# Rebalancing the last tiles: tile 14's transposes moved to the vector engine, layer order chosen per step, and a separate pipelined tail for the final tile's MLP

A Trainium2 kernel in raw Bass, reviewed for correctness before it was run.

## The reference

~~~python
import numpy as np
import jax
import jax.numpy as jnp
def _softmax(x, axis=-1):
    return jax.nn.softmax(x, axis=axis)
def _gelu(x):
    return jax.nn.gelu(x, approximate=True)
def _silu(x):
    return jax.nn.silu(x)
def _sigmoid(x):
    return jax.nn.sigmoid(x)
def _layernorm(x, axis=-1, eps=1e-05):
    m = jnp.mean(x, axis=axis, keepdims=True)
    v = jnp.var(x, axis=axis, keepdims=True)
    return (x - m) / jnp.sqrt(v + eps)
def _scatter_add(tgt, idx, src, axis=0):
    return tgt.at[idx].add(src)
def _segment_sum(src, seg, n):
    return jax.ops.segment_sum(src, seg, n)
kernel_name = 'mk_dlrm_tower_d1_rec_r8_5cd529'
def setup_inputs(seed: int=0):
    np.random.seed(seed)
    _w = jnp.asarray
    def _rec_inputs():
        import jax
        import jax.numpy as jnp
        _tk = jax.random.key(seed)
        ids = jnp.stack([jax.random.randint(jax.random.fold_in(_tk, 200 + f), (2048,), 0, v, jnp.int32) for f, v in enumerate([12500, 1250, 1250, 12500, 125000, 1250, 1250, 12500, 12500, 12500, 1000, 12500, 12500, 1000, 1250, 12500, 1250, 1000, 1250, 1000, 1250, 1000, 1250, 1000, 1000, 1250])], axis=1)
        tbl_0 = 0.05 * jax.random.normal(jax.random.fold_in(_tk, 500 + 0), (12500, 128), jnp.float32)
        tbl_1 = 0.05 * jax.random.normal(jax.random.fold_in(_tk, 500 + 1), (1250, 128), jnp.float32)
        tbl_2 = 0.05 * jax.random.normal(jax.random.fold_in(_tk, 500 + 2), (1250, 128), jnp.float32)
        tbl_3 = 0.05 * jax.random.normal(jax.random.fold_in(_tk, 500 + 3), (12500, 128), jnp.float32)
        tbl_4 = 0.05 * jax.random.normal(jax.random.fold_in(_tk, 500 + 4), (125000, 128), jnp.float32)
        tbl_5 = 0.05 * jax.random.normal(jax.random.fold_in(_tk, 500 + 5), (1250, 128), jnp.float32)
        tbl_6 = 0.05 * jax.random.normal(jax.random.fold_in(_tk, 500 + 6), (1250, 128), jnp.float32)
        tbl_7 = 0.05 * jax.random.normal(jax.random.fold_in(_tk, 500 + 7), (12500, 128), jnp.float32)
        tbl_8 = 0.05 * jax.random.normal(jax.random.fold_in(_tk, 500 + 8), (12500, 128), jnp.float32)
        tbl_9 = 0.05 * jax.random.normal(jax.random.fold_in(_tk, 500 + 9), (12500, 128), jnp.float32)
        tbl_10 = 0.05 * jax.random.normal(jax.random.fold_in(_tk, 500 + 10), (1000, 128), jnp.float32)
        tbl_11 = 0.05 * jax.random.normal(jax.random.fold_in(_tk, 500 + 11), (12500, 128), jnp.float32)
        tbl_12 = 0.05 * jax.random.normal(jax.random.fold_in(_tk, 500 + 12), (12500, 128), jnp.float32)
        tbl_13 = 0.05 * jax.random.normal(jax.random.fold_in(_tk, 500 + 13), (1000, 128), jnp.float32)
        tbl_14 = 0.05 * jax.random.normal(jax.random.fold_in(_tk, 500 + 14), (1250, 128), jnp.float32)
        tbl_15 = 0.05 * jax.random.normal(jax.random.fold_in(_tk, 500 + 15), (12500, 128), jnp.float32)
        tbl_16 = 0.05 * jax.random.normal(jax.random.fold_in(_tk, 500 + 16), (1250, 128), jnp.float32)
        tbl_17 = 0.05 * jax.random.normal(jax.random.fold_in(_tk, 500 + 17), (1000, 128), jnp.float32)
        tbl_18 = 0.05 * jax.random.normal(jax.random.fold_in(_tk, 500 + 18), (1250, 128), jnp.float32)
        tbl_19 = 0.05 * jax.random.normal(jax.random.fold_in(_tk, 500 + 19), (1000, 128), jnp.float32)
        tbl_20 = 0.05 * jax.random.normal(jax.random.fold_in(_tk, 500 + 20), (1250, 128), jnp.float32)
        tbl_21 = 0.05 * jax.random.normal(jax.random.fold_in(_tk, 500 + 21), (1000, 128), jnp.float32)
        tbl_22 = 0.05 * jax.random.normal(jax.random.fold_in(_tk, 500 + 22), (1250, 128), jnp.float32)
        tbl_23 = 0.05 * jax.random.normal(jax.random.fold_in(_tk, 500 + 23), (1000, 128), jnp.float32)
        tbl_24 = 0.05 * jax.random.normal(jax.random.fold_in(_tk, 500 + 24), (1000, 128), jnp.float32)
        tbl_25 = 0.05 * jax.random.normal(jax.random.fold_in(_tk, 500 + 25), (1250, 128), jnp.float32)
        _rk = jax.random.fold_in(_tk, 7)
        r_dense_features = -0.000520686 + 1.00062 * jax.random.normal(jax.random.fold_in(_rk, 101), (2048, 128), jnp.float32)
        W_top1 = 0.0405887 * jax.random.normal(jax.random.fold_in(_tk, 801), (607, 512), jnp.float32)
        W_top2 = 0.0441942 * jax.random.normal(jax.random.fold_in(_tk, 802), (512, 256), jnp.float32)
        W_top3 = 0.0625 * jax.random.normal(jax.random.fold_in(_tk, 803), (256, 1), jnp.float32)
        b_top1 = jnp.zeros((512,), jnp.float32)
        b_top2 = jnp.zeros((256,), jnp.float32)
        return (r_dense_features, ids, tbl_0, tbl_1, tbl_2, tbl_3, tbl_4, tbl_5, tbl_6, tbl_7, tbl_8, tbl_9, tbl_10, tbl_11, tbl_12, tbl_13, tbl_14, tbl_15, tbl_16, tbl_17, tbl_18, tbl_19, tbl_20, tbl_21, tbl_22, tbl_23, tbl_24, tbl_25, W_top1, b_top1, W_top2, b_top2, W_top3)
    r_dense_features, ids, tbl_0, tbl_1, tbl_2, tbl_3, tbl_4, tbl_5, tbl_6, tbl_7, tbl_8, tbl_9, tbl_10, tbl_11, tbl_12, tbl_13, tbl_14, tbl_15, tbl_16, tbl_17, tbl_18, tbl_19, tbl_20, tbl_21, tbl_22, tbl_23, tbl_24, tbl_25, W_top1, b_top1, W_top2, b_top2, W_top3 = _rec_inputs()
    def _L0_rec_setup():
        import jax, jax.numpy as jnp
        import numpy as np
        F = 26
        key = jax.random.key(seed)
        k1, k2 = jax.random.split(key)
        B, D = (2048, 128)
        dense_features = jax.random.normal(k1, (B, D), dtype=jnp.float32)
        sparse_features = jax.random.normal(k2, (B, F, D), dtype=jnp.float32)
        return {'dense_features': dense_features, 'sparse_features': sparse_features}
    _L0_rec_all = _L0_rec_setup()
    _L0_rec_in = {k: v for k, v in _L0_rec_all.items() if k in ()}
    del _L0_rec_all
    return {'r_dense_features': r_dense_features, 'ids': ids, 'tbl_0': tbl_0, 'tbl_1': tbl_1, 'tbl_2': tbl_2, 'tbl_3': tbl_3, 'tbl_4': tbl_4, 'tbl_5': tbl_5, 'tbl_6': tbl_6, 'tbl_7': tbl_7, 'tbl_8': tbl_8, 'tbl_9': tbl_9, 'tbl_10': tbl_10, 'tbl_11': tbl_11, 'tbl_12': tbl_12, 'tbl_13': tbl_13, 'tbl_14': tbl_14, 'tbl_15': tbl_15, 'tbl_16': tbl_16, 'tbl_17': tbl_17, 'tbl_18': tbl_18, 'tbl_19': tbl_19, 'tbl_20': tbl_20, 'tbl_21': tbl_21, 'tbl_22': tbl_22, 'tbl_23': tbl_23, 'tbl_24': tbl_24, 'tbl_25': tbl_25, 'W_top1': W_top1, 'b_top1': b_top1, 'W_top2': W_top2, 'b_top2': b_top2, 'W_top3': W_top3}
def reference(r_dense_features, ids, tbl_0, tbl_1, tbl_2, tbl_3, tbl_4, tbl_5, tbl_6, tbl_7, tbl_8, tbl_9, tbl_10, tbl_11, tbl_12, tbl_13, tbl_14, tbl_15, tbl_16, tbl_17, tbl_18, tbl_19, tbl_20, tbl_21, tbl_22, tbl_23, tbl_24, tbl_25, W_top1, b_top1, W_top2, b_top2, W_top3):
    import jax
    import jax.numpy as jnp
    def _L0_rec_ref(dense_features, sparse_features):
        import jax, jax.numpy as jnp
        import numpy as np
        F = 26
        B, D = dense_features.shape
        combined = jnp.concatenate((dense_features[:, None, :], sparse_features), axis=1)
        interactions = jnp.einsum('bfd,bgd->bfg', combined, combined)
        iu, ju = jnp.triu_indices(F + 1, k=1)
        interactions_flat = interactions[:, iu, ju]
        return jnp.concatenate((dense_features, interactions_flat), axis=1)
    e = jnp.stack([tbl_0[ids[:, 0]], tbl_1[ids[:, 1]], tbl_2[ids[:, 2]], tbl_3[ids[:, 3]], tbl_4[ids[:, 4]], tbl_5[ids[:, 5]], tbl_6[ids[:, 6]], tbl_7[ids[:, 7]], tbl_8[ids[:, 8]], tbl_9[ids[:, 9]], tbl_10[ids[:, 10]], tbl_11[ids[:, 11]], tbl_12[ids[:, 12]], tbl_13[ids[:, 13]], tbl_14[ids[:, 14]], tbl_15[ids[:, 15]], tbl_16[ids[:, 16]], tbl_17[ids[:, 17]], tbl_18[ids[:, 18]], tbl_19[ids[:, 19]], tbl_20[ids[:, 20]], tbl_21[ids[:, 21]], tbl_22[ids[:, 22]], tbl_23[ids[:, 23]], tbl_24[ids[:, 24]], tbl_25[ids[:, 25]]], axis=1)
    z = _L0_rec_ref(r_dense_features, e)
    z = z.reshape(z.shape[0], -1)
    h = jnp.concatenate([z, r_dense_features], axis=1)
    h = jnp.maximum(h @ W_top1 + b_top1, 0.0)
    h = jnp.maximum(h @ W_top2 + b_top2, 0.0)
    y = h @ W_top3
    return y
_drawn_inputs = setup_inputs
def setup_inputs(seed=0):
    import zlib
    import numpy as np
    out = dict(_drawn_inputs(seed))
    spreads = {'b_top1': (0.0, 0.1), 'b_top2': (0.0, 0.1)}
    factors = {}
    for name, (base, spread) in spreads.items():
        noise = np.random.default_rng([zlib.crc32(name.encode()), seed]).standard_normal(out[name].shape)
        drawn = base * np.exp(spread * noise) if base else spread * noise
        out[name] = jnp.asarray(drawn.astype(out[name].dtype))
    for name, factor in factors.items():
        out[name] = (out[name] * factor).astype(out[name].dtype)
    return out
~~~

## The kernel before

This version passed the check below.

~~~python
import numpy as np
import concourse.bass as bass
from concourse import mybir
from contextlib import ExitStack
F32 = mybir.dt.float32
F32R = mybir.dt.float32r
I32 = mybir.dt.int32
ALU = mybir.AluOpType
ACT = mybir.ActivationFunctionType
P = 128
D = 128
BATCH = 2048
TILES = BATCH // P
JT = 4
BLOCKS = TILES // JT
BS = JT * P
N_TABLES = 26
SMALL = (10, 13, 17, 19, 21, 23, 24)
LARGE = tuple(f for f in range(N_TABLES) if f not in SMALL)
SMALL_ROWS = 1000
CH = 8
CP = SMALL_ROWS // CH
NS, NG = len(SMALL), len(LARGE)
FIXED = 1 + NS
SLOTS = FIXED + NG
ORDER = (0,) + tuple(1 + f for f in SMALL) + tuple(1 + f for f in LARGE)
W = 32
GS = 4
GROUPS = P // GS
BANK = 512
GB = 4
BUF_BANKS = 2
BUF_GROUPS = GB * BUF_BANKS
BUFS = GROUPS // BUF_GROUPS
PAIRS = SLOTS * (SLOTS - 1) // 2
DELTAS = PAIRS // SLOTS
XW = SLOTS + DELTAS
PC = 3
PR = PAIRS // PC
H1, H2 = 512, 256
N1, N2 = H1 // P, H2 // P
VT = 15
TB = 4
TURNS = [(i, min(TB, NG - i)) for i in range(VT, NG, TB)]
TURNS_ALL = [(i, min(TB, NG - i)) for i in range(0, NG, TB)]
NT = len(TURNS)
NT_ALL = len(TURNS_ALL)
LOOKS = max(NT - 1, 1)
BEFORE_PAIRS = 7
EVEN = (NS + 1) // 2
VC = 6
ODD = NS // 2
FIRST_ALL = 14
def turns_of(tile):
    return TURNS if tile < FIRST_ALL else TURNS_ALL
def uses(j):
    return j * (NT + 1)
def last_uses(t):
    return sum(len(turns_of(tile)) for tile in range(TILES - JT + 1, t + 1))
START_USES = EVEN + NT_ALL
BLOCK_USES = uses(JT)
LOOP_USES = START_USES + BLOCK_USES * (BLOCKS - 1)
def tower_program(nc, gather_ids, small_ids, dense_cols, dense_rows, small_tables, large_tables,
                  w_pairs, w_dense, w_dense2, w2, w3, b1, b2, y):
    ctx = ExitStack()
    with ctx:
        def sb(name, shape, dt=F32):
            return ctx.enter_context(nc.sbuf_tensor(name, shape, dt))
        def sem(name):
            return ctx.enter_context(nc.semaphore(name))
        rows = [sb(f"rows{i}", [P, NG, D]) for i in range(2)]
        feats = [sb(f"feats{i}", [P, P * W]) for i in range(2)]
        fixed = sb("fixed", [P, FIXED, 2 * BS])
        onehot = [sb(f"onehot{i}", [CP, CH, BS], F32R) for i in range(2)]
        table_hi = sb("table_hi", [CP, NS, CH * D], F32R)
        table_lo = sb("table_lo", [CP, NS, CH * D], F32R)
        wanted = [sb(f"wanted{i}", [CP, BS], I32) for i in range(2)]
        row_no_i = sb("row_no_i", [CP, CH], I32)
        row_no = sb("row_no", [CP, CH])
        minus_row_no = sb("minus_row_no", [CP, CH])
        one = sb("one", [CP, 1])
        ids = [sb(f"ids{i}", [P, NG], I32) for i in range(JT)]
        ident = sb("ident", [P, P])
        diag = sb("diag", [P, SLOTS * GROUPS])
        table = sb("table", [P, W * XW])
        pairs = sb("pairs", [P, PAIRS])
        pairs_t = sb("pairs_t", [PR, PC * P])
        dense = [sb(f"dense{i}", [P, P]) for i in range(JT)]
        w1_sb = sb("w1_sb", [P, (PC + 1) * H1])
        w2_sb = sb("w2_sb", [P, N1 * H2])
        w3_sb = sb("w3_sb", [P, N2])
        b1_sb = sb("b1_sb", [P, N1])
        b2_sb = sb("b2_sb", [P, N2])
        h1 = sb("h1", [P, N1 * P])
        h2 = sb("h2", [P, N2 * P])
        y_sb = sb("y_sb", [1, 2 * P])
        turn = [ctx.enter_context(nc.psum_tensor(f"turn{i}", [P, BANK], F32)) for i in range(2)]
        prod = [ctx.enter_context(nc.psum_tensor(f"prod{i}", [P, BUF_BANKS * BANK], F32)) for i in range(2)]
        mlp_a = ctx.enter_context(nc.psum_tensor("mlp_a", [P, BANK], F32))
        mlp_b = ctx.enter_context(nc.psum_tensor("mlp_b", [P, BANK], F32))
        ids_in = [sem(f"ids_in{i}") for i in range(JT)]
        gather_begun = sem("gather_begun")
        gathered_v = [sem(f"gathered_v{i}") for i in range(2)]
        gathered_t = [sem(f"gathered_t{i}") for i in range(2)]
        turned_v = sem("turned_v")
        wanted_in = [sem(f"wanted_in{i}") for i in range(2)]
        raw_in = [sem(f"raw_in{k}") for k in range(NS)]
        dense_cols_in = sem("dense_cols_in")
        dense_in = [sem(f"dense_in{i}") for i in range(JT)]
        w_dense_in = sem("w_dense_in")
        w_in = sem("w_in")
        w1_ready = sem("w1_ready")
        ident_zero = sem("ident_zero")
        ident_ready = sem("ident_ready")
        row_no_made = sem("row_no_made")
        row_no_ready = sem("row_no_ready")
        pads_ready = sem("pads_ready")
        hi_ready = sem("hi_ready")
        lo_ready = sem("lo_ready")
        onehot_begun = sem("onehot_begun")
        distance_made = sem("distance_made")
        onehot_rest_ready = sem("onehot_rest_ready")
        onehot_ready = sem("onehot_ready")
        turn_full = sem("turn_full")
        turn_read = sem("turn_read")
        look_full = sem("look_full")
        look_read = sem("look_read")
        fixed_placed = sem("fixed_placed")
        prod_full = sem("prod_full")
        prod_read = sem("prod_read")
        table_made = sem("table_made")
        table_wrapped = sem("table_wrapped")
        pairs_ready = sem("pairs_ready")
        pairs_turned = sem("pairs_turned")
        pairs_t_ready = sem("pairs_t_ready")
        l1_full = sem("l1_full")
        h1_ready = sem("h1_ready")
        l2_full = sem("l2_full")
        h2_ready = sem("h2_ready")
        l3_full = sem("l3_full")
        y_ready = sem("y_ready")
        y_stored = sem("y_stored")
        def feats_by_slot(i):
            return feats[i][:, :].rearrange("d (b w) -> d w b", w=W)
        block = ctx.enter_context(nc.Block())
        @block.sync
        def _(sp):
            def load_wanted(blk, k):
                v = NS * blk + k
                if not (isinstance(v, int) and v < 2):
                    sp.wait_ge(onehot_ready, v if k == 0 else v - 1)
                    made = v - 1 if k == 0 else v - 2
                    if isinstance(made, int) and 1 <= made < NS:
                        sp.wait_ge(onehot_rest_ready, made)
                sp.dma_start(wanted[k % 2][:, :], small_ids[bass.ds(blk, 1), k, :].broadcast_to([CP, BS]))\
                    .then_inc(wanted_in[k % 2], 16)
            def store_result(t, j):
                sp.wait_ge(y_ready, t + 1)
                sp.dma_start(y[bass.ds(t, 1), :], y_sb[:, (j % 2) * P:(j % 2 + 1) * P]).then_inc(y_stored, 16)
            def load_table(k):
                sp.dma_start(fixed[0:CP, 1 + k, :], small_tables[k].rearrange("(p c) d -> p (c d)", c=CH))\
                    .then_inc(raw_in[k], 16)
            load_wanted(0, 0)
            load_table(0)
            load_wanted(0, 1)
            load_table(1)
            sp.dma_start(ids[1][:, :], gather_ids[1]).then_inc(ids_in[1], 16)
            load_table(2)
            load_table(3)
            sp.dma_start(fixed[:, 0, 0:BS], dense_cols[0]).then_inc(dense_cols_in, 16)
            for k in range(2, NS):
                load_wanted(0, k)
                if k + 2 < NS:
                    load_table(k + 2)
                if k == 2:
                    for j in range(2, JT):
                        sp.dma_start(ids[j][:, :], gather_ids[j]).then_inc(ids_in[j], 16)
                if k == 3:
                    sp.dma_start(w1_sb[:, PC * H1:], w_dense).then_inc(w_dense_in, 16)
                    sp.dma_start(table[:, 0:H1], w_dense2).then_inc(w_dense_in, 16)
                if k == NS - 1:
                    sp.dma_start(w1_sb[0:PR, 0:PC * H1].rearrange("p (c n) -> p c n", c=PC),
                                 w_pairs.rearrange("c p n -> p c n")).then_inc(w_in, 16)
                    sp.dma_start(w2_sb[:, :].rearrange("p (c n) -> p c n", c=N1),
                                 w2.rearrange("(c p) n -> p c n", c=N1)).then_inc(w_in, 16)
                    sp.dma_start(w3_sb[:, :], w3).then_inc(w_in, 16)
                if k == 4:
                    sp.dma_start(b1_sb[:, :], b1).then_inc(w_in, 16)
                    sp.dma_start(b2_sb[:, :], b2).then_inc(w_in, 16)
                    for j in range(JT):
                        sp.dma_start(dense[j][:, :], dense_rows[j]).then_inc(dense_in[j], 16)
            load_wanted(1, 0)
            load_wanted(1, 1)
            def step_loads(b, j, more):
                if j < JT - 1:
                    for k in range(2 * j + 2, min(2 * j + 4, NS)):
                        load_wanted(b + 1, k)
                elif more:
                    load_wanted(b + 2, 0)
                    load_wanted(b + 2, 1)
                sp.wait_ge(l1_full, JT * b + j + 1)
                sp.dma_start(ids[j][:, :], gather_ids[bass.ds(JT * b + JT + j, 1)]
                             .rearrange("a p n -> (a p) n")).then_inc(ids_in[j], 16)
                sp.dma_start(dense[j][:, :], dense_rows[bass.ds(JT * b + JT + j, 1)]
                             .rearrange("a p n -> (a p) n")).then_inc(dense_in[j], 16)
                store_result(JT * b + j, j)
            def block_loads(b, more):
                sp.wait_ge(dense_cols_in, 16 * b + 16)
                sp.dma_start(fixed[:, 0, bass.ds(BS * ((b + 1) % 2), BS)], dense_cols[bass.ds(b + 1, 1)]
                             .rearrange("a p n -> (a p) n")).then_inc(dense_cols_in, 16)
                for j in range(JT):
                    step_loads(b, j, more)
            with sp.Fori(0, BLOCKS - 2) as b:
                block_loads(b, True)
            block_loads(BLOCKS - 2, False)
            for j in range(JT):
                store_result(JT * (BLOCKS - 1) + j, j)
            sp.wait_ge(y_stored, 16 * TILES)
        @block.gpsimd
        def _(gp):
            gp.iota(row_no_i[:, :], pattern=[[1, CH]], base=0, channel_multiplier=CH).then_inc(row_no_made, 1)
            gp.memset(ident[:, :], 0.0).then_inc(ident_zero, 1)
            def gather(j, ids_use):
                gp.wait_ge(ids_in[j], 16 * ids_use)
                gp.sem_inc(gather_begun, 1)
                for g in range(NG):
                    gp.indirect_dma_start(rows[j % 2][:, g, :], None, large_tables[g],
                                          bass.IndirectOffsetOnAxis(ap=ids[j][:, g:g + 1], axis=0))\
                        .then_inc((gathered_v if g < VT else gathered_t)[j % 2], 16)
            gather(0, 1)
            gp.wait_ge(ident_zero, 1)
            gp.affine_select(out=ident[:, :], in_=ident[:, :], compare_op=ALU.not_equal, fill=1.0,
                             base=0, pattern=[[-1, P]], channel_multiplier=1).then_inc(ident_ready, 1)
            gather(1, 1)
            def refill(b, i):
                gp.wait_ge(turn_full, START_USES + BLOCK_USES * b + (uses(i - 1) + NT if i else -1))
                gp.wait_ge(turned_v, JT * b + i + 1)
                gather((2 + i) % JT, b + 1 + (2 + i) // JT)
            with gp.Fori(0, BLOCKS - 1) as b:
                for i in range(JT):
                    refill(b, i)
            refill(BLOCKS - 1, 0)
            refill(BLOCKS - 1, 1)
        @block.scalar
        def _(act):
            def empty_features(i, banks, base, turns=TURNS):
                for n, (g, m) in enumerate(turns):
                    act.wait_ge(turn_full, base + n + 1)
                    nc.scalar.activation(feats_by_slot(i)[:, FIXED + g:FIXED + g + m, :],
                                         turn[(banks + n) % 2][:, 0:m * P].rearrange("d (f b) -> d f b", f=m),
                                         ACT.Copy).then_inc(turn_read, 1)
            def empty_even(k, half, bank, base):
                act.wait_ge(turn_full, base + 1)
                nc.scalar.activation(fixed[:, 1 + k, bass.ds(BS * half, BS)], turn[bank % 2][:, :], ACT.Copy)\
                    .then_inc(turn_read, 1)
            def empty_odd(k, half, full):
                act.wait_ge(look_full, full)
                nc.scalar.activation(fixed[:, 1 + k, bass.ds(BS * half, BS)], mlp_b[:, :], ACT.Copy)\
                    .then_inc(look_read, 1)
            def read_products(tile, i):
                act.wait_ge(prod_full, BUFS * tile + i + 1)
                for s in range(GS):
                    last = nc.scalar.activation(diag_part(diag, s, i), prod_part(prod[i % 2], s), ACT.Copy)
                last.then_inc(prod_read, 1)
            act.dma_start(ids[0][:, :], gather_ids[0]).then_inc(ids_in[0], 16)
            def empty_first(k):
                if k % 2:
                    empty_odd(k, 0, k // 2 + 1)
                elif k < NS - 1:
                    empty_even(k, 0, k // 2 + START_USES % 2, k // 2)
                else:
                    empty_even(k, 0, 1, START_USES - 1)
            def one_hot_rest(k):
                act.wait_ge(wanted_in[k % 2], 16 * (k // 2 + 1))
                for c in range(VC, CH):
                    nc.scalar.activation(onehot[k % 2][:, c, :], wanted[k % 2][:, :], ACT.Abs,
                                         bias=minus_row_no[:, c:c + 1]).then_inc(distance_made, 1)
                act.wait_ge(distance_made, k * (CH - VC))
                last = nc.scalar.activation(onehot[k % 2][:, VC:CH, :], onehot[k % 2][:, VC:CH, :].bitcast(F32),
                                            ACT.Relu, bias=one[:, :], scale=-1.0)
                last.then_inc(onehot_rest_ready, 1)
            act.wait_ge(row_no_ready, 3)
            nc.scalar.activation(y_sb[0:1, 0:1], one[0:1, :], ACT.Relu)
            def round_table(k):
                act.wait_ge(raw_in[k], 16)
                nc.scalar.activation(table_hi[:, k, :], fixed[0:CP, 1 + k, :], ACT.Copy).then_inc(hi_ready, 1)
            round_table(0)
            for k in range(NS):
                if k + 1 < NS:
                    round_table(k + 1)
                if k:
                    if k >= 2:
                        if k % 2:
                            act.wait_ge(look_full, k // 2)
                        else:
                            act.wait_ge(turn_full, k // 2)
                    one_hot_rest(k)
                if k:
                    empty_first(k - 1)
            act.wait_ge(pads_ready, 2)
            empty_features(0, EVEN - 1 + START_USES % 2, EVEN - 1, TURNS_ALL)
            empty_first(NS - 1)
            for i in range(BUFS):
                read_products(0, i)
            act.wait_ge(w_in, 5 * 16)
            def copy_pairs(t):
                act.wait_ge(pairs_turned, t + 1)
                nc.scalar.activation(pairs_t[:, :], mlp_a[0:PR, 0:PC * P], ACT.Copy).then_inc(pairs_t_ready, 1)
            def finish_first_layer(t):
                act.wait_ge(l1_full, t + 1)
                for n in range(N1):
                    last = nc.scalar.activation(h1[:, n * P:(n + 1) * P], mlp_b[:, n * P:(n + 1) * P], ACT.Relu,
                                                bias=b1_sb[:, n:n + 1])
                last.then_inc(h1_ready, 1)
            def finish_second_layer(t):
                act.wait_ge(l2_full, t + 1)
                for n in range(N2):
                    last = nc.scalar.activation(h2[:, n * P:(n + 1) * P], mlp_a[:, n * P:(n + 1) * P], ACT.Relu,
                                                bias=b2_sb[:, n:n + 1])
                last.then_inc(h2_ready, 1)
            def copy_result(t, j):
                act.wait_ge(l3_full, t + 1)
                if j:
                    act.wait_ge(y_stored, 16 * t)
                nc.scalar.activation(y_sb[:, (j % 2) * P:(j % 2 + 1) * P], mlp_b[0:1, 0:P],
                                     ACT.Copy).then_inc(y_ready, 1)
            def step(b, j):
                base = START_USES + BLOCK_USES * b + uses(j)
                bank = uses(j)
                t = JT * b + j
                empty_features((j + 1) % 2, bank, base)
                if j:
                    empty_odd(2 * j - 1, (b + 1) % 2, ODD * (b + 1) + j)
                copy_pairs(t)
                empty_even(2 * j, (b + 1) % 2, bank + NT, base + NT)
                finish_first_layer(t)
                read_products(t + 1, 0)
                read_products(t + 1, 1)
                finish_second_layer(t)
                read_products(t + 1, 2)
                copy_result(t, j)
                read_products(t + 1, 3)
            with act.Fori(0, BLOCKS - 1) as b:
                for j in range(JT):
                    step(b, j)
            for t in range(TILES - JT, TILES - 1):
                copy_pairs(t)
                empty_features((t + 1) % 2, last_uses(t), LOOP_USES + last_uses(t), turns_of(t + 1))
                finish_first_layer(t)
                for i in range(BUFS):
                    read_products(t + 1, i)
                finish_second_layer(t)
                copy_result(t, t % JT)
            copy_pairs(TILES - 1)
            finish_first_layer(TILES - 1)
            finish_second_layer(TILES - 1)
            copy_result(TILES - 1, JT - 1)
        @block.vector
        def _(dve):
            def one_hot(k, cs, use):
                if cs[0] == 0:
                    dve.wait_ge(wanted_in[k % 2], 16 * use)
                for c in cs:
                    made = nc.vector.tensor_scalar(onehot[k % 2][:, c, :], wanted[k % 2][:, :], row_no[:, c:c + 1],
                                                   None, ALU.is_equal)
                made.then_inc(onehot_begun if cs[-1] < VC - 1 else onehot_ready, 1)
            def place_fixed(i, j, half):
                nc.vector.tensor_copy(feats_by_slot(i)[:, 0:FIXED, :],
                                      fixed[:, :, bass.ds(BS * half + j * P, P)]).then_inc(fixed_placed, 1)
            def turn_rows(i, arrivals, quadrants=range(P // W)):
                dve.wait_ge(gathered_v[i], 16 * VT * arrivals)
                for qb in quadrants:
                    for qd in range(D // W):
                        last = nc.vector.transpose(
                            feats_by_slot(i)[W * qd:W * (qd + 1), FIXED:FIXED + VT, W * qb:W * (qb + 1)],
                            rows[i][W * qb:W * (qb + 1), 0:VT, W * qd:W * (qd + 1)])
                if quadrants[-1] == P // W - 1:
                    last.then_inc(turned_v, 1)
            def make_pairs(tile):
                dve.wait_ge(prod_read, BUFS * (tile + 1))
                nc.vector.transpose(table[:, :].rearrange("p (f g) -> p g f", g=XW)[:, 0:SLOTS, :],
                                    diag[:, :].rearrange("p (g n) -> p g n", n=GROUPS)).then_inc(table_made, 1)
                dve.wait_ge(table_made, tile + 1)
                rows_of = table[:, :].rearrange("p (f g) -> p f g", g=XW)[:, SLOTS - DELTAS:SLOTS, :]
                nc.vector.tensor_copy(rows_of[:, :, SLOTS:XW], rows_of[:, :, 0:DELTAS]).then_inc(table_wrapped, 1)
                dve.wait_ge(table_wrapped, tile + 1)
                if not (isinstance(tile, int) and tile == 0):
                    dve.wait_ge(pairs_turned, tile)
                nc.vector.tensor_copy(pairs[:, :].rearrange("p (f k) -> p f k", k=DELTAS),
                                      table[:, 1:1 + SLOTS * (XW + 1)]
                                      .rearrange("p (f g) -> p f g", g=XW + 1)[:, :, 0:DELTAS])\
                    .then_inc(pairs_ready, 1)
            nc.vector.memset(one[:, :], 1.0).then_inc(row_no_ready, 1)
            dve.wait_ge(row_no_made, 1)
            nc.vector.tensor_copy(row_no[:, :], row_no_i[:, :]).then_inc(row_no_ready, 1)
            nc.vector.tensor_scalar(minus_row_no[:, :], row_no_i[:, :], -1.0, None, ALU.mult).then_inc(row_no_ready, 1)
            for i in range(2):
                nc.vector.memset(feats[i][:, :].rearrange("d (b w) -> d b w", w=W)[:, :, SLOTS:W], 0.0)\
                    .then_inc(pads_ready, 1)
            dve.wait_ge(row_no_ready, 3)
            for k in range(NS):
                if k >= 2:
                    if k % 2:
                        dve.wait_ge(look_full, k // 2)
                    else:
                        dve.wait_ge(turn_full, k // 2)
                if k:
                    one_hot(k, range(VC), k // 2 + 1)
                else:
                    one_hot(0, range(CH // 2), 1)
                    one_hot(0, range(CH // 2, CH), 1)
                dve.wait_ge(hi_ready, k + 1)
                nc.vector.tensor_tensor(table_lo[:, k, :], fixed[0:CP, 1 + k, :],
                                        table_hi[:, k, :].bitcast(F32), ALU.subtract).then_inc(lo_ready, 1)
            dve.wait_ge(w_dense_in, 32)
            nc.vector.tensor_tensor(w1_sb[:, PC * H1:], w1_sb[:, PC * H1:], table[:, 0:H1], ALU.add)\
                .then_inc(w1_ready, 1)
            dve.wait_ge(turn_read, EVEN - 1)
            dve.wait_ge(look_read, ODD)
            dve.wait_ge(dense_cols_in, 16)
            nc.vector.tensor_copy(feats_by_slot(0)[:, 0:FIXED - 1, :], fixed[:, 0:FIXED - 1, 0:P])
            dve.wait_ge(turn_read, START_USES)
            nc.vector.tensor_copy(feats_by_slot(0)[:, FIXED - 1:FIXED, :], fixed[:, FIXED - 1:FIXED, 0:P])\
                .then_inc(fixed_placed, 1)
            dve.sem_inc(turned_v, 1)
            one_hot(0, range(CH), EVEN + 1)
            turn_rows(1, 1, range(2))
            make_pairs(0)
            turn_rows(1, 1, range(2, P // W))
            def step(b, j, look_up, more, turn_next):
                base = START_USES + BLOCK_USES * b
                t = JT * b + j
                even, odd = EVEN * (b + 1), ODD * (b + 1)
                if j < JT - 1:
                    place_fixed((j + 1) % 2, j + 1, b % 2)
                if look_up and j < JT - 1:
                    dve.wait_ge(look_full, odd + j)
                    one_hot(2 * j + 1, range(CH), odd + j + 1)
                    dve.wait_ge(turn_full, base + uses(j + 1))
                    one_hot(2 * j + 2, range(CH), even + j + 2)
                if j == JT - 1:
                    dve.wait_ge(turn_read, base + BLOCK_USES)
                    dve.wait_ge(look_read, ODD * (b + 2))
                    dve.wait_ge(dense_cols_in, 16 * (b + 2))
                    place_fixed((j + 1) % 2, 0, (b + 1) % 2)
                    if more:
                        one_hot(0, range(CH), even + EVEN + 1)
                if turn_next:
                    turn_rows(j % 2, 2 * b + j // 2 + 2, range(2))
                make_pairs(t + 1)
                if turn_next:
                    turn_rows(j % 2, 2 * b + j // 2 + 2, range(2, P // W))
            with dve.Fori(0, BLOCKS - 2) as b:
                for j in range(JT):
                    step(b, j, True, True, True)
            for j in range(JT):
                step(BLOCKS - 2, j, True, False, True)
            for j in range(JT - 1):
                step(BLOCKS - 1, j, False, False, TILES - JT + j + 2 < FIRST_ALL)
        @block.tensor
        def _(pe):
            def turn_bank(bank, filled):
                if not (isinstance(filled, int) and filled < 2):
                    pe.wait_ge(turn_read, filled - 1)
                return turn[bank % 2]
            def look_up_one(k, bank, c, part, first, final):
                return nc.tensor.matmul(bank[:, :], part[:, k, c * D:(c + 1) * D], onehot[k % 2][:, c, :],
                                        start=first, stop=final)
            def look_up_part(k, bank, chunks):
                last = None
                for c in chunks:
                    look_up_one(k, bank, c, table_hi, c == 0, False)
                    last = look_up_one(k, bank, c, table_lo, False, c == CH - 1)
                return last
            def look_up_first(k, bank):
                pe.wait_ge(hi_ready, k + 1)
                if k == 0:
                    pe.wait_ge(onehot_begun, 1)
                else:
                    pe.wait_ge(onehot_ready, k + 1)
                for c in range(CH):
                    if k == 0 and c == CH // 2:
                        pe.wait_ge(onehot_ready, 1)
                    if k and c == VC:
                        pe.wait_ge(onehot_rest_ready, k)
                    look_up_one(k, bank, c, table_hi, c == 0, False)
                pe.wait_ge(lo_ready, k + 1)
                for c in range(CH):
                    last = look_up_one(k, bank, c, table_lo, False, c == CH - 1)
                return last
            def turn_features(i, arrivals, bank, filled, turns=TURNS, odd=None, ready=0, tile=None):
                if turns[0][0] < VT:
                    pe.wait_ge(gathered_v[i], 16 * VT * arrivals)
                for n, (g, m) in enumerate(turns):
                    if g + m > VT >= g:
                        pe.wait_ge(gathered_t[i], 16 * (NG - VT) * arrivals)
                    to = turn_bank(bank + n, filled + n)
                    for f in range(m):
                        last = nc.tensor.transpose(to[:, f * P:(f + 1) * P], rows[i][:, g + f, :], ident[:, :])
                    last.then_inc(turn_full, 1)
                    if odd is not None and n < LOOKS:
                        if n == 0:
                            pe.wait_ge(y_ready, tile - 1)
                            pe.wait_ge(onehot_ready, ready)
                        looked = look_up_part(odd, mlp_b, range(CH * n // LOOKS, CH * (n + 1) // LOOKS))
                        if n == LOOKS - 1:
                            looked.then_inc(look_full, 1)
            def products(tile, parity, i):
                n = BUFS * tile + i
                if not (isinstance(n, int) and n < 2):
                    pe.wait_ge(prod_read, n - 1)
                x = feats[parity]
                for g in range(BUF_GROUPS):
                    own = x[:, (i * BUF_GROUPS + g) * P:(i * BUF_GROUPS + g + 1) * P]
                    at = (g // GB) * BANK + (g % GB) * GS * SLOTS
                    last = nc.tensor.matmul(prod[i % 2][:, at:at + GS * SLOTS], own,
                                            own.rearrange("d (s w) -> d s w", w=W)[:, :, 0:SLOTS],
                                            start=True, stop=True)
                last.then_inc(prod_full, 1)
            for k in range(NS):
                if k == NS - 1:
                    pe.wait_ge(ident_ready, 1)
                    turn_features(0, 1, EVEN - 1 + START_USES % 2, EVEN - 1, TURNS_ALL)
                if k % 2:
                    if k > 1:
                        pe.wait_ge(look_read, k // 2)
                    look_up_first(k, mlp_b).then_inc(look_full, 1)
                elif k < NS - 1:
                    look_up_first(k, turn_bank(k // 2 + START_USES % 2, k // 2)).then_inc(turn_full, 1)
                else:
                    look_up_first(k, turn_bank(1, START_USES - 1)).then_inc(turn_full, 1)
            pe.wait_ge(turn_read, START_USES)
            pe.wait_ge(fixed_placed, 1)
            for i in range(BUFS):
                products(0, 0, i)
            pe.wait_ge(w1_ready, 1)
            pe.wait_ge(w_in, 5 * 16)
            def turn_pairs(t):
                pe.wait_ge(pairs_ready, t + 1)
                for c in range(PC):
                    last = nc.tensor.transpose(mlp_a[0:PR, c * P:(c + 1) * P], pairs[:, c * PR:(c + 1) * PR],
                                               ident[:, :])
                last.then_inc(pairs_turned, 1)
            def first_layer(b, j):
                t = JT * b + j
                pe.wait_ge(pairs_t_ready, t + 1)
                pe.wait_ge(dense_in[j], 16 * (b + 1))
                if not (isinstance(t, int) and t == 0):
                    pe.wait_ge(y_ready, t)
                for n in range(N1):
                    for c in range(PC):
                        nc.tensor.matmul(mlp_b[:, n * P:(n + 1) * P], w1_sb[0:PR, c * H1 + n * P:c * H1 + (n + 1) * P],
                                         pairs_t[:, c * P:(c + 1) * P], start=(c == 0), stop=False)
                    last = nc.tensor.matmul(mlp_b[:, n * P:(n + 1) * P],
                                            w1_sb[:, PC * H1 + n * P:PC * H1 + (n + 1) * P],
                                            dense[j][:, :], start=False, stop=True)
                last.then_inc(l1_full, 1)
            def second_layer(t):
                pe.wait_ge(h1_ready, t + 1)
                for n in range(N2):
                    for c in range(N1):
                        last = nc.tensor.matmul(mlp_a[:, n * P:(n + 1) * P],
                                                w2_sb[:, c * H2 + n * P:c * H2 + (n + 1) * P],
                                                h1[:, c * P:(c + 1) * P], start=(c == 0), stop=(c == N1 - 1))
                last.then_inc(l2_full, 1)
            def third_layer(t):
                pe.wait_ge(h2_ready, t + 1)
                for c in range(N2):
                    last = nc.tensor.matmul(mlp_b[0:1, 0:P], w3_sb[:, c:c + 1],
                                            h2[:, c * P:(c + 1) * P], start=(c == 0), stop=(c == N2 - 1))
                last.then_inc(l3_full, 1)
            def step(b, j):
                base = START_USES + BLOCK_USES * b + uses(j)
                bank = uses(j)
                t = JT * b + j
                turn_features((j + 1) % 2, 2 * b + (j + 1) // 2 + 1, bank, base, TURNS,
                              2 * j - 1 if j else None, NS * (b + 1) + 2 * j, t + 1)
                even = turn_bank(bank + NT, base + NT)
                pe.wait_ge(onehot_ready, NS * (b + 1) + 2 * j + 1)
                before = 0 if j else BEFORE_PAIRS
                look_up_part(2 * j, even, range(before))
                turn_pairs(t)
                look_up_part(2 * j, even, range(before, CH)).then_inc(turn_full, 1)
                if j:
                    pe.wait_ge(look_read, ODD * (b + 1) + j)
                first_layer(b, j)
                wait_for_features(t + 1, base + NT)
                products(t + 1, (j + 1) % 2, 0)
                products(t + 1, (j + 1) % 2, 1)
                second_layer(t)
                products(t + 1, (j + 1) % 2, 2)
                third_layer(t)
                products(t + 1, (j + 1) % 2, 3)
            def wait_for_features(t, turns):
                pe.wait_ge(turn_read, turns)
                pe.wait_ge(fixed_placed, t + 1)
                if not (isinstance(t, int) and t >= FIRST_ALL):
                    pe.wait_ge(turned_v, t + 1)
            with pe.Fori(0, BLOCKS - 1) as b:
                for j in range(JT):
                    step(b, j)
            for t in range(TILES - JT, TILES - 1):
                turn_pairs(t)
                turn_features((t + 1) % 2, (t + 1) // 2 + 1, last_uses(t), LOOP_USES + last_uses(t), turns_of(t + 1))
                first_layer(t // JT, t % JT)
                wait_for_features(t + 1, LOOP_USES + last_uses(t + 1))
                for i in range(BUFS):
                    products(t + 1, (t + 1) % 2, i)
                second_layer(t)
                third_layer(t)
            turn_pairs(TILES - 1)
            first_layer(BLOCKS - 1, JT - 1)
            second_layer(TILES - 1)
            third_layer(TILES - 1)
def prod_part(buf, s):
    return buf[W * s:W * (s + 1), :].rearrange("p (k r) -> p k r", k=BUF_BANKS)[:, :, 0:GB * GS * SLOTS]\
        .rearrange("p k (g r) -> p k g r", g=GB)[:, :, :, s * SLOTS:(s + 1) * SLOTS]
def diag_part(diag, s, i):
    return diag[W * s:W * (s + 1), :].rearrange("p (f n) -> p n f", n=GROUPS)[
        :, i * BUF_GROUPS:(i + 1) * BUF_GROUPS, :].rearrange("p (k g) f -> p k g f", k=BUF_BANKS)
def kernel(**inputs):
    import concourse.bacc as bacc
    from concourse import mybir as _mybir
    from concourse.bass_utils import run_bass_kernel_spmd
    arr = {k: np.ascontiguousarray(v) for k, v in inputs.items()}
    ids, x, w1 = arr["ids"], arr["r_dense_features"], arr["W_top1"]
    by_column = ids.reshape(TILES, GS, GROUPS, N_TABLES).transpose(0, 2, 1, 3).reshape(TILES, P, N_TABLES)
    x_column = x.reshape(TILES, GS, GROUPS, D).transpose(0, 2, 1, 3).reshape(BLOCKS, BS, D)
    first = np.arange(SLOTS).repeat(DELTAS)
    second = (first + np.tile(np.arange(1, DELTAS + 1), SLOTS)) % SLOTS
    a, c = np.array(ORDER)[first], np.array(ORDER)[second]
    lo, hi = np.minimum(a, c), np.maximum(a, c)
    pair_row = D + lo * SLOTS - lo * (lo + 1) // 2 + hi - lo - 1
    feeds = {
        "gather_ids": by_column[:, :, list(LARGE)],
        "small_ids": by_column.reshape(BLOCKS, BS, N_TABLES)[:, :, list(SMALL)].transpose(0, 2, 1),
        "dense_cols": x_column.transpose(0, 2, 1),
        "dense_rows": x.reshape(TILES, P, D).transpose(0, 2, 1),
        **{f"tbl_{f}": arr[f"tbl_{f}"] for f in range(N_TABLES)},
        "w_pairs": w1[pair_row].reshape(PC, PR, H1),
        "w_dense": w1[:D],
        "w_dense2": w1[D + PAIRS:],
        "w2": arr["W_top2"],
        "w3": arr["W_top3"].reshape(N2, P).T,
        "b1": arr["b_top1"].reshape(N1, P).T,
        "b2": arr["b_top2"].reshape(N2, P).T,
    }
    feeds = {f"in_{k}": np.ascontiguousarray(v) for k, v in feeds.items()}
    nc = bacc.Bacc("TRN2", target_bir_lowering=False, num_devices=1)
    ap = {k: nc.dram_tensor(k, v.shape, _mybir.dt.from_np(v.dtype), kind="ExternalInput").ap()
          for k, v in feeds.items()}
    y = nc.dram_tensor("out_y", (TILES, P), F32, kind="ExternalOutput").ap()
    tower_program(nc, ap["in_gather_ids"], ap["in_small_ids"], ap["in_dense_cols"], ap["in_dense_rows"],
                  [ap[f"in_tbl_{f}"] for f in SMALL], [ap[f"in_tbl_{f}"] for f in LARGE],
                  ap["in_w_pairs"], ap["in_w_dense"], ap["in_w_dense2"], ap["in_w2"], ap["in_w3"],
                  ap["in_b1"], ap["in_b2"], y)
    r = run_bass_kernel_spmd(nc, [feeds], core_ids=[0])
    return r.results[0]["out_y"].reshape(BATCH, 1)
~~~

## The change

The change shortens the end of the kernel. Tile 14 now has its first 15 features transposed by the vector engine like the tiles before it, and the fourth step of each block runs its second and third layers after all four product groups. For the last tile, the dense part of the first layer starts early in the freed product banks. Its layers are handed over slice by slice with `tail_*` semaphores, and tile 14's third layer moves to `turn[0]` so that it no longer stands before the last pair transposes.

~~~diff
--- before.py
+++ after.py
@@ -37,8 +37,10 @@
 XW = SLOTS + DELTAS
 PC = 3
 PR = PAIRS // PC
 H1, H2 = 512, 256
+SECOND_AFTER = (1, 1, 1, 3)
+THIRD_AFTER = (2, 2, 2, 3)
 N1, N2 = H1 // P, H2 // P
 VT = 15
 TB = 4
 TURNS = [(i, min(TB, NG - i)) for i in range(VT, NG, TB)]
@@ -49,9 +51,9 @@
 BEFORE_PAIRS = 7
 EVEN = (NS + 1) // 2
 VC = 6
 ODD = NS // 2
-FIRST_ALL = 14
+FIRST_ALL = TILES - 1
 def turns_of(tile):
     return TURNS if tile < FIRST_ALL else TURNS_ALL
 def uses(j):
     return j * (NT + 1)
@@ -137,10 +139,16 @@
         h1_ready = sem("h1_ready")
         l2_full = sem("l2_full")
         h2_ready = sem("h2_ready")
         l3_full = sem("l3_full")
+        tail_l1_full = sem("tail_l1_full")
+        tail_h1_ready = sem("tail_h1_ready")
+        tail_l2_full = sem("tail_l2_full")
+        tail_h2_ready = sem("tail_h2_ready")
         y_ready = sem("y_ready")
         y_stored = sem("y_stored")
+        def tail_bank(n):
+            return prod[n // BUF_BANKS][:, (n % BUF_BANKS) * BANK:(n % BUF_BANKS) * BANK + P]
         def feats_by_slot(i):
             return feats[i][:, :].rearrange("d (b w) -> d w b", w=W)
         block = ctx.enter_context(nc.Block())
         @block.sync
@@ -317,13 +325,13 @@
                 for n in range(N2):
                     last = nc.scalar.activation(h2[:, n * P:(n + 1) * P], mlp_a[:, n * P:(n + 1) * P], ACT.Relu,
                                                 bias=b2_sb[:, n:n + 1])
                 last.then_inc(h2_ready, 1)
-            def copy_result(t, j):
+            def copy_result(t, j, bank=mlp_b):
                 act.wait_ge(l3_full, t + 1)
                 if j:
                     act.wait_ge(y_stored, 16 * t)
-                nc.scalar.activation(y_sb[:, (j % 2) * P:(j % 2 + 1) * P], mlp_b[0:1, 0:P],
+                nc.scalar.activation(y_sb[:, (j % 2) * P:(j % 2 + 1) * P], bank[0:1, 0:P],
                                      ACT.Copy).then_inc(y_ready, 1)
             def step(b, j):
                 base = START_USES + BLOCK_USES * b + uses(j)
                 bank = uses(j)
@@ -333,14 +341,14 @@
                     empty_odd(2 * j - 1, (b + 1) % 2, ODD * (b + 1) + j)
                 copy_pairs(t)
                 empty_even(2 * j, (b + 1) % 2, bank + NT, base + NT)
                 finish_first_layer(t)
-                read_products(t + 1, 0)
-                read_products(t + 1, 1)
-                finish_second_layer(t)
-                read_products(t + 1, 2)
-                copy_result(t, j)
-                read_products(t + 1, 3)
+                for i in range(BUFS):
+                    read_products(t + 1, i)
+                    if i == SECOND_AFTER[j]:
+                        finish_second_layer(t)
+                    if i == THIRD_AFTER[j]:
+                        copy_result(t, j)
             with act.Fori(0, BLOCKS - 1) as b:
                 for j in range(JT):
                     step(b, j)
             for t in range(TILES - JT, TILES - 1):
@@ -349,12 +357,20 @@
                 finish_first_layer(t)
                 for i in range(BUFS):
                     read_products(t + 1, i)
                 finish_second_layer(t)
-                copy_result(t, t % JT)
+                if t < TILES - 2:
+                    copy_result(t, t % JT)
             copy_pairs(TILES - 1)
-            finish_first_layer(TILES - 1)
-            finish_second_layer(TILES - 1)
+            copy_result(TILES - 2, JT - 2, turn[0])
+            for n in range(N1):
+                act.wait_ge(tail_l1_full, n + 1)
+                nc.scalar.activation(h1[:, n * P:(n + 1) * P], tail_bank(n), ACT.Relu, bias=b1_sb[:, n:n + 1])\
+                    .then_inc(tail_h1_ready, 1)
+            for n in range(N2):
+                act.wait_ge(tail_l2_full, n + 1)
+                nc.scalar.activation(h2[:, n * P:(n + 1) * P], turn[n][:, 0:P], ACT.Relu, bias=b2_sb[:, n:n + 1])\
+                    .then_inc(tail_h2_ready, 1)
             copy_result(TILES - 1, JT - 1)
         @block.vector
         def _(dve):
             def one_hot(k, cs, use):
@@ -562,12 +578,12 @@
                         last = nc.tensor.matmul(mlp_a[:, n * P:(n + 1) * P],
                                                 w2_sb[:, c * H2 + n * P:c * H2 + (n + 1) * P],
                                                 h1[:, c * P:(c + 1) * P], start=(c == 0), stop=(c == N1 - 1))
                 last.then_inc(l2_full, 1)
-            def third_layer(t):
+            def third_layer(t, bank=mlp_b):
                 pe.wait_ge(h2_ready, t + 1)
                 for c in range(N2):
-                    last = nc.tensor.matmul(mlp_b[0:1, 0:P], w3_sb[:, c:c + 1],
+                    last = nc.tensor.matmul(bank[0:1, 0:P], w3_sb[:, c:c + 1],
                                             h2[:, c * P:(c + 1) * P], start=(c == 0), stop=(c == N2 - 1))
                 last.then_inc(l3_full, 1)
             def step(b, j):
                 base = START_USES + BLOCK_USES * b + uses(j)
@@ -584,14 +600,14 @@
                 if j:
                     pe.wait_ge(look_read, ODD * (b + 1) + j)
                 first_layer(b, j)
                 wait_for_features(t + 1, base + NT)
-                products(t + 1, (j + 1) % 2, 0)
-                products(t + 1, (j + 1) % 2, 1)
-                second_layer(t)
-                products(t + 1, (j + 1) % 2, 2)
-                third_layer(t)
-                products(t + 1, (j + 1) % 2, 3)
+                for i in range(BUFS):
+                    products(t + 1, (j + 1) % 2, i)
+                    if i == SECOND_AFTER[j]:
+                        second_layer(t)
+                    if i == THIRD_AFTER[j]:
+                        third_layer(t)
             def wait_for_features(t, turns):
                 pe.wait_ge(turn_read, turns)
                 pe.wait_ge(fixed_placed, t + 1)
                 if not (isinstance(t, int) and t >= FIRST_ALL):
@@ -606,13 +622,35 @@
                 wait_for_features(t + 1, LOOP_USES + last_uses(t + 1))
                 for i in range(BUFS):
                     products(t + 1, (t + 1) % 2, i)
                 second_layer(t)
-                third_layer(t)
+                if t < TILES - 2:
+                    third_layer(t)
+            pe.wait_ge(dense_in[JT - 1], 16 * BLOCKS)
+            pe.wait_ge(prod_read, BUFS * TILES)
+            for n in range(N1):
+                nc.tensor.matmul(tail_bank(n), w1_sb[:, PC * H1 + n * P:PC * H1 + (n + 1) * P], dense[JT - 1][:, :],
+                                 start=True, stop=False)
             turn_pairs(TILES - 1)
-            first_layer(BLOCKS - 1, JT - 1)
-            second_layer(TILES - 1)
-            third_layer(TILES - 1)
+            third_layer(TILES - 2, turn[0])
+            pe.wait_ge(pairs_t_ready, TILES)
+            for n in range(N1):
+                for c in range(PC):
+                    last = nc.tensor.matmul(tail_bank(n), w1_sb[0:PR, c * H1 + n * P:c * H1 + (n + 1) * P],
+                                            pairs_t[:, c * P:(c + 1) * P], start=False, stop=(c == PC - 1))
+                last.then_inc(tail_l1_full, 1)
+            pe.wait_ge(y_ready, TILES - 1)
+            for n in range(N2):
+                for c in range(N1):
+                    pe.wait_ge(tail_h1_ready, c + 1)
+                    last = nc.tensor.matmul(turn[n][:, 0:P], w2_sb[:, c * H2 + n * P:c * H2 + (n + 1) * P],
+                                            h1[:, c * P:(c + 1) * P], start=(c == 0), stop=(c == N1 - 1))
+                last.then_inc(tail_l2_full, 1)
+            for c in range(N2):
+                pe.wait_ge(tail_h2_ready, c + 1)
+                last = nc.tensor.matmul(mlp_b[0:1, 0:P], w3_sb[:, c:c + 1], h2[:, c * P:(c + 1) * P],
+                                        start=(c == 0), stop=(c == N2 - 1))
+            last.then_inc(l3_full, 1)
 def prod_part(buf, s):
     return buf[W * s:W * (s + 1), :].rearrange("p (k r) -> p k r", k=BUF_BANKS)[:, :, 0:GB * GS * SLOTS]\
         .rearrange("p k (g r) -> p k g r", g=GB)[:, :, :, s * SLOTS:(s + 1) * SLOTS]
 def diag_part(diag, s, i):
~~~

## The check

The check is the build for the chip, then a run in the instruction-level simulator with its race detector on. The run must end, and the outputs must be finite and agree with the reference within bounds. The ways it can end:

A. it passes
B. a data race: two accesses to the same memory (SBUF, PSUM or DRAM) that nothing orders, a PSUM bank conflict among them
C. a semaphore race: a wait that different increments can meet, or an increment or clear that is not ordered with a wait and can change what the wait sees
D. deadlock or hang: instructions wait on each other for ever, whether the build finds the cycle, the simulator stops, or the run times out
E. NaN or inf turns up in an output or on the way
F. wrong values: finite, but they differ from the reference by more than the check allows
G. a read of memory that was never written or still holds another tile's data, or an access out of bounds
H. the build refuses the kernel: no space, an operand or instruction that the hardware rules do not allow, or a check of the builder such as low-precision accumulation
I. the chip stops the program with an error

## The review, before the run

Constants: TILES 16, BUFS 4, NT 1, NT_ALL 5, START_USES 9, BLOCK_USES 8, LOOP_USES 33. FIRST_ALL is now 15.

**Tile 14 on DVE: safe.**
- Step(3,0) now calls `turn_rows(0, 8, …)`. Its wait is gathered_v[0] ≥ 1920, the eighth arrival in `rows[0]`.
- `refill(3,0)` needs turn_full ≥ 32 and turned_v ≥ 13. Both are reached in block 2, so there is no cycle.
- `feats[0]` is free because DVE already passed make_pairs(12), which waits for prod_read ≥ 52.
- turned_v reaches 15, which matches wait_for_features(14).

**Turn counts: safe.** last_uses(13), (14) and (15) are 1, 2 and 7. Tile 14 takes use 35 in `turn[1]`. Tile 15 takes uses 36 to 40, starting in `turn[0]`. PE and ACT compute the same banks, and the final wait is turn_read ≥ 40.

**Step order for j = 3: safe.** finish_second_layer(t) now follows read_products(t+1, 3), so prod_read no longer covers its read of `mlp_a`. PE still runs third_layer(t), with its h2_ready ≥ t+1 wait, before the next turn_pairs. first_layer of the next step waits for y_ready before it reuses `mlp_b`.

**Tail product banks: safe.** PE waits for prod_read ≥ 64. The four `tail_bank(n)` slices lie in four different banks, so the open accumulation groups do not clear each other's bits. dense_in[3] reaches 64.

**Tail turn banks, h1, h2, mlp_b: safe.**
- third_layer(14) writes `turn[0]` after turn_read ≥ 40.
- The tail second layer waits for y_ready ≥ 15 before reusing `turn[0]`.
- h1 and h2 are rewritten only after later PE increments.
- `mlp_b` was last read by finish_first_layer(14), which h1_ready ≥ 15 covers.
- l3_full reaches 16. y_ready and y_stored agree with their waits.

**`mlp_a` at the end: not safe.** This place deserves the least trust.

PE's order is now second_layer(14) into `mlp_a[:, 0:256]`, the dense matmuls, `turn_pairs(TILES - 1)` into `mlp_a[0:117, 0:384]`, and only then `third_layer(TILES - 2, turn[0])`. ACT reads `mlp_a[:, 0:256]` in finish_second_layer(14). The old tail ran third_layer(14) first, and its `pe.wait_ge(h2_ready, t + 1)` was what held turn_pairs(15) behind that read. Now this wait comes after the overwrite.

The remaining waits before turn_pairs(15) do not replace it:
- dense_in[3] ≥ 64 depends on a load issued after l1_full ≥ 12.
- prod_read ≥ 64 comes from read_products(15, 3), which stands before finish_second_layer(14) in ACT's program.
- pairs_ready ≥ 16 comes from make_pairs(15). It waits for the same prod_read ≥ 64, DVE's own table_made and table_wrapped, and pairs_turned ≥ 15. None of them includes h2_ready or a later ACT increment.
- l2_full orders ACT's read after PE's write. It does not order the next PE write after the read.

So ACT's read of tile 14's second layer and PE's transposes into the same 117 partitions and 256 columns have no ordering path. They also share a PSUM bank, and the Trainium skill page on PSUM says that two engines in one bank and quadrant at once collide.

By rough timing the ACT read may finish first. After the last products, ACT needs about 2.5 µs through finish_second_layer, and DVE needs nearly 3 µs to produce the pairs. That margin is not an order, and a detector that follows semaphores should report it. If the write came first, tile 14's h2 would be built from transposed pairs.

**Numerics and build.** Only the summation order changes in the last first layer. Shapes, dtypes and K = 117 operands match first_layer, and PSUM still uses eight banks.

Chances: A 8%, B 86%, C 2%, D 1%, E 0.5%, F 1%, G 0.5%, H 0.5%, I 0.5%.
Forecast: B.

## The result

The version failed with a data race.

~~~text
PsumBankConflict: PSUM bank conflict (core 0): PE WRITE(mlp_a) and the earlier Activation READ(mlp_a) both use PSUM bank 6, partitions 0-31, and nothing orders them: the earlier instruction is Activation instruction #454 and engine PE is only synchronized with Activation instructions through #452. Two engines may not access one 2048-byte PSUM bank within the same 32-partition quadrant at the same time, reads included and whether or not their bytes overlap (here partitions 0-127 on Activation and 0-116 on PE): the bank is one single-ported RAM per partition and the hardware does not arbitrate. On trn2 the NEFF runs to completion and NRT reports TRAINIUM_NC_ERROR_TYPE_PSUM_COLLISION (NRT_EXEC_COMPLETED_WITH_ERR, code 1004), a colliding read can return corrupted data and a colliding Activation or DVE write is mostly dropped; measured for every pairing of a PE write, an Activation read or write and a DVE read or write in one block, clean across quadrants and across banks. Order the two with a semaphore wait, or put them on different banks. (neuron-cc's scheduler fences such pairs, in a pass concourse does not run; Tile serializes the accesses to each PSUM bank.)
Prior Instruction I-1333 : ACT Activation out=[dt.float32@h2_set+128:[[256, 128], [1, 128]]] in=[dt.float32@mlp_a_set+128:[[512, 128], [1, 128]], dt.float32@b2_sb_set+1:[[2, 128], [1, 1]], 1, 0] func=ActivationFunctionType.Relu  update:S[h2_ready]++1
Current Instruction I-3011 :  PE Matmult wait:S[pairs_ready]>=16 out=[dt.float32@mlp_a_set:[[512, 117], [1, 128]]] in=[dt.float32@ident_set:[[128, 128], [1, 128]], dt.float32@pairs_set:[[351, 128], [1, 117]]] start_tensor_calc=True stop_tensor_calc=True is_transpose=True tile_size=(128, 128) tile_position=(0, 0) 
~~~

## The repair

A later version passed the same check. Against the failing version:

~~~diff
--- before.py
+++ after.py
@@ -630,6 +630,7 @@
             for n in range(N1):
                 nc.tensor.matmul(tail_bank(n), w1_sb[:, PC * H1 + n * P:PC * H1 + (n + 1) * P], dense[JT - 1][:, :],
                                  start=True, stop=False)
+            pe.wait_ge(h2_ready, TILES - 1)
             turn_pairs(TILES - 1)
             third_layer(TILES - 2, turn[0])
             pe.wait_ge(pairs_t_ready, TILES)
~~~

## Why

**The fault.** `mlp_a` holds two things in turn: the pair transposes of one tile and the second layer of the same or an earlier tile. At the end PE writes the second layer of tile 14 there, ACT reads it in `finish_second_layer(t)`, and PE then writes the transposes of tile 15.

Before the change PE ran `second_layer(14)`, `third_layer(14)` and `turn_pairs(15)`. The first line of `third_layer`, `pe.wait_ge(h2_ready, t + 1)`, serves the matmuls that read `h2`. By its place it also kept `turn_pairs(15)` behind ACT's read of `mlp_a`.

The change skips that call with `if t < TILES - 2:` and puts `third_layer(TILES - 2, turn[0])` after `turn_pairs(TILES - 1)`. The h2_ready wait moved with it, so it now comes after the write that it used to hold back.

**What orders the pair now.** The waits left on PE between the second layer and the transposes are these:
- `pe.wait_ge(dense_in[JT - 1], 16 * BLOCKS)` rests on a load issued after l1_full ≥ 12, far earlier.
- `pe.wait_ge(prod_read, BUFS * TILES)` is met by the last of the four activations of `read_products(15, 3)`.
- `pairs_ready` ≥ 16 comes through `make_pairs(15)`, whose newest ACT source is the same prod_read ≥ 64.

On ACT, `finish_second_layer(14)` follows `read_products(15, 3)`. Its two activations come straight after the one that brings prod_read to 64.

**The message.** The current instruction waits for `S[pairs_ready]>=16` and writes 117 partitions by 128 columns of `mlp_a` as a transpose: the first of `turn_pairs(15)`. The prior one reads `mlp_a` from column 128, writes `h2` from column 128 and updates `h2_ready`: the n = 1 slice of `finish_second_layer`. Its tile must be 14, because each earlier tile's read is covered by its own `third_layer` wait, which PE has passed.

The numbers agree. The reader is ACT #454, and PE is synchronized through #452. Counting back, #453 would be the n = 0 slice and #452 the last activation of `read_products(15, 3)`.

The reported pair touches different columns, so the report is about the bank. The bytes are unordered too. The first transpose writes the columns that the n = 0 slice reads, and the second writes columns 128 to 255, which #454 reads.

**The repair.** Its one line, `pe.wait_ge(h2_ready, TILES - 1)`, stands right before `turn_pairs(TILES - 1)`. h2_ready rises once per tile in `finish_second_layer`, 12 times in the loop and three times for tiles 12 to 14. So 15 is reached only at the n = 1 slice of tile 14, the instruction reported.

This is a real edge from the last read to the next write, so it cures the fault. It adds no cycle: ACT's read waits for l2_full ≥ 15, which PE raises before this wait. Standing after the dense matmuls, it leaves their early start as it was. The equal wait inside `third_layer(TILES - 2, turn[0])` is now redundant.

Nothing else was altered, and that version passed. The new `FIRST_ALL`, the per-step order, the tail banks and the `tail_*` semaphores therefore had no part in this failure.

**Not settled.** Whether the two accesses would overlap in time, or the write come first, is not shown. What tile 14's outputs would have been is not run.

## On a chip

Harm is possible on a chip: the Trainium skill's page "PSUM — Partial Sum Buffer" and the tool message both say that a PE write and an Activation read in one bank and quadrant at once raise a collision error (status 1004) and can corrupt the read. By the code, if the transposes came wholly before the read, tile 14's `h2` would be built from pair data on partitions 0 to 116, without any collision. Whether the timing would bring either about is not shown.

## The review in hindsight

The review was right in letter and in place. The deciding step was to ask what the moved call had been guarding: "its `pe.wait_ge(h2_ready, t + 1)` was what held turn_pairs(15) behind that read. Now this wait comes after the overwrite." It then traced what each remaining wait rests on and found none that reaches past prod_read ≥ 64 on ACT. The message's #452 against #454 shows the same gap.

It also kept apart two directions that are easy to confuse: l2_full orders the read after the earlier write, but not the next write after the read.

One weak spot is the timing remark. "About 2.5 µs" and "nearly 3 µs" are given without a calculation, and no run shows them. The forecast did not rest on them.

Its clearance of the j = 3 step order, the turn counts, the tail banks and the semaphore totals is borne out by the passing version, which keeps all of those lines.

## What to carry to other kernels

When a call is moved later or skipped, list the waits inside it and find every buffer that they protected by position, not only the operands of that call. For each PSUM bank used in turn, name the increment that the last read itself, or a later compute instruction of the reading engine, carries and the wait that stands before the next write. A semaphore raised by the same engine just before that read does not cover it. Disjoint columns do not help: two engines in one bank and quadrant need an order even where their bytes differ.
